# Reordered software pipeline of the sorted expert FFN across the sync, scalar and tensor queues

A Trainium2 kernel in raw Bass, reviewed for correctness before it was run.

## The reference

~~~python
import numpy as np
import jax
import jax.numpy as jnp
def _softmax(x, axis=-1):
    return jax.nn.softmax(x, axis=axis)
def _gelu(x):
    return jax.nn.gelu(x, approximate=True)
def _silu(x):
    return jax.nn.silu(x)
def _sigmoid(x):
    return jax.nn.sigmoid(x)
def _layernorm(x, axis=-1, eps=1e-05):
    m = jnp.mean(x, axis=axis, keepdims=True)
    v = jnp.var(x, axis=axis, keepdims=True)
    return (x - m) / jnp.sqrt(v + eps)
def _scatter_add(tgt, idx, src, axis=0):
    return tgt.at[idx].add(src)
def _segment_sum(src, seg, n):
    return jax.ops.segment_sum(src, seg, n)
kernel_name = 'mk_lm_tower_d1_tok_ids1024_r4_4e2a29'
def setup_inputs(seed: int=0):
    np.random.seed(seed)
    _w = jnp.asarray
    def _rec_inputs():
        import jax
        import jax.numpy as jnp
        _rk = jax.random.key(seed)
        x = jax.random.randint(jax.random.fold_in(_rk, 1), (4, 512), 0, 12564, jnp.int32)
        return x
    x = _rec_inputs()
    def _L0_tok_setup():
        import jax, jax.numpy as jnp
        import numpy as np
        VOCAB = 50257
        NUM_DIM = 256
        BATCH = 4
        SEQ = 1024
        key = jax.random.key(seed)
        k_tok, k_w, k_b = jax.random.split(key, 3)
        tokens = jax.random.randint(k_tok, (BATCH, SEQ), 0, VOCAB)
        weight = jax.random.normal(k_w, (NUM_DIM, VOCAB), dtype=jnp.float32) * 0.02
        bias = jax.random.normal(k_b, (NUM_DIM,), dtype=jnp.float32) * 0.02
        return {'tokens': tokens, 'weight': weight, 'bias': bias}
    _L0_tok_all = _L0_tok_setup()
    _L0_tok_in = {k: v for k, v in _L0_tok_all.items() if k in ('weight', 'bias')}
    del _L0_tok_all
    def _L0_attn_setup():
        import jax, jax.numpy as jnp
        import numpy as np
        B, T, C = (4, 256, 256)
        HS = 64
        H = C // HS
        D_W, D_A, D_V, D_G = (64, 64, 32, 128)
        EPS = 0.00064
        def _wkv(r, w, k, v, a, b):
            Bv, Tv, Cv = r.shape
            rs = lambda t: t.reshape(Bv, Tv, H, HS)
            r, k, v, a, b = (rs(r), rs(k), rs(v), rs(a), rs(b))
            wd = jnp.exp(-jnp.exp(rs(w)))
            def step(S, xs):
                r_, w_, k_, v_, a_, b_ = xs
                sa = jnp.einsum('bhij,bhj->bhi', S, a_)
                S = S * w_[:, :, None, :] + sa[..., None] * b_[:, :, None, :] + v_[..., None] * k_[:, :, None, :]
                y = jnp.einsum('bhij,bhj->bhi', S, r_)
                return (S, y)
            xs = tuple((jnp.swapaxes(t, 0, 1) for t in (r, wd, k, v, a, b)))
            S0 = jnp.zeros((Bv, H, HS, HS), r.dtype)
            _, ys = jax.lax.scan(step, S0, xs)
            return jnp.swapaxes(ys, 0, 1).reshape(Bv, Tv, Cv)
        def _forward(x, x_r, x_w, x_k, x_v, x_a, x_g, w0, w1, w2, a0, a1, a2, v0, v1, v2, g1, g2, k_k, k_a, r_k, Wr, Wk, Wv, Wo, ln_w, ln_b):
            Bv, Tv, Cv = x.shape
            xx = jnp.concatenate([jnp.zeros_like(x[:, :1]), x[:, :-1]], axis=1) - x
            xr = x + xx * x_r
            xw = x + xx * x_w
            xk = x + xx * x_k
            xv = x + xx * x_v
            xa = x + xx * x_a
            xg = x + xx * x_g
            r = xr @ Wr
            w = -jax.nn.softplus(-(w0 + jnp.tanh(xw @ w1) @ w2)) - 0.5
            k = xk @ Wk
            v = xv @ Wv
            v_first = jax.lax.stop_gradient(v)
            v = v + (v_first - v) * jax.nn.sigmoid(v0 + xv @ v1 @ v2)
            a = jax.nn.sigmoid(a0 + xa @ a1 @ a2)
            g = jax.nn.sigmoid(xg @ g1) @ g2
            kk = k * k_k
            kkh = kk.reshape(Bv, Tv, H, HS)
            kkh = kkh / jnp.maximum(jnp.linalg.norm(kkh, axis=-1, keepdims=True), 1e-12)
            kk = kkh.reshape(Bv, Tv, Cv)
            k = k * (1 + (a - 1) * k_a)
            y = _wkv(r, w, k, v, -kk, kk * a)
            yh = y.reshape(Bv, Tv, H, HS)
            mu = jnp.mean(yh, axis=-1, keepdims=True)
            var = jnp.var(yh, axis=-1, keepdims=True)
            y = ((yh - mu) / jnp.sqrt(var + EPS)).reshape(Bv, Tv, Cv) * ln_w + ln_b
            rt = (r.reshape(Bv, Tv, H, HS) * k.reshape(Bv, Tv, H, HS) * r_k).sum(-1, keepdims=True) * v.reshape(Bv, Tv, H, HS)
            y = y + rt.reshape(Bv, Tv, Cv)
            return y * g @ Wo
        key = jax.random.key(seed)
        ks = jax.random.split(key, 28)
        it = iter(range(28))
        n = lambda shape, std: jax.random.normal(ks[next(it)], shape, jnp.float32) * std
        s = C ** (-0.5)
        return {'x': n((B, T, C), 1.0), 'x_r': n((1, 1, C), 0.01), 'x_w': n((1, 1, C), 0.01), 'x_k': n((1, 1, C), 0.01), 'x_v': n((1, 1, C), 0.01), 'x_a': n((1, 1, C), 0.01), 'x_g': n((1, 1, C), 0.01), 'w0': n((1, 1, C), 0.02), 'w1': n((C, D_W), 0.04), 'w2': n((D_W, C), 0.04), 'a0': n((1, 1, C), 0.02), 'a1': n((C, D_A), 0.04), 'a2': n((D_A, C), 0.04), 'v0': n((1, 1, C), 0.02), 'v1': n((C, D_V), 0.04), 'v2': n((D_V, C), 0.04), 'g1': n((C, D_G), 0.04), 'g2': n((D_G, C), 0.04), 'k_k': n((1, 1, C), 0.02), 'k_a': n((1, 1, C), 0.02), 'r_k': n((H, HS), 0.1) + 0.1 * jnp.arange(H, dtype=jnp.float32)[:, None], 'Wr': n((C, C), s), 'Wk': n((C, C), s), 'Wv': n((C, C), s), 'Wo': n((C, C), s), 'ln_w': jnp.ones((C,), jnp.float32), 'ln_b': jnp.zeros((C,), jnp.float32)}
    _L0_attn_all = _L0_attn_setup()
    _L0_attn_in = {k: v for k, v in _L0_attn_all.items() if k in ('x_r', 'x_w', 'x_k', 'x_v', 'x_a', 'x_g', 'w0', 'w1', 'w2', 'a0', 'a1', 'a2', 'v0', 'v1', 'v2', 'g1', 'g2', 'k_k', 'k_a', 'r_k', 'Wr', 'Wk', 'Wv', 'Wo', 'ln_w', 'ln_b')}
    del _L0_attn_all
    def _L0_ffn_setup():
        import jax, jax.numpy as jnp
        import numpy as np
        B, T, E, C, H, G = (2, 512, 8, 256, 512, 16)
        key = jax.random.key(seed)
        ks = jax.random.split(key, 7)
        return {'hidden_states': jax.random.normal(ks[0], (B, T, C), jnp.float32), 'w_red': jax.random.normal(ks[1], (C, G), jnp.float32) * 0.02, 'wg': jax.random.normal(ks[2], (E, G), jnp.float32), 'W1': jax.random.normal(ks[3], (E, C, H), jnp.float32) * 0.02, 'b1': jax.random.normal(ks[4], (E, H), jnp.float32) * 0.02, 'W2': jax.random.normal(ks[5], (E, H, C), jnp.float32) * 0.02, 'b2': jax.random.normal(ks[6], (E, C), jnp.float32) * 0.02}
    _L0_ffn_all = _L0_ffn_setup()
    _L0_ffn_in = {k: v for k, v in _L0_ffn_all.items() if k in ('w_red', 'wg', 'W1', 'b1', 'W2', 'b2')}
    del _L0_ffn_all
    return {'x': x, 'L0_tok_weight': _L0_tok_in['weight'], 'L0_tok_bias': _L0_tok_in['bias'], 'L0_attn_x_r': _L0_attn_in['x_r'], 'L0_attn_x_w': _L0_attn_in['x_w'], 'L0_attn_x_k': _L0_attn_in['x_k'], 'L0_attn_x_v': _L0_attn_in['x_v'], 'L0_attn_x_a': _L0_attn_in['x_a'], 'L0_attn_x_g': _L0_attn_in['x_g'], 'L0_attn_w0': _L0_attn_in['w0'], 'L0_attn_w1': _L0_attn_in['w1'], 'L0_attn_w2': _L0_attn_in['w2'], 'L0_attn_a0': _L0_attn_in['a0'], 'L0_attn_a1': _L0_attn_in['a1'], 'L0_attn_a2': _L0_attn_in['a2'], 'L0_attn_v0': _L0_attn_in['v0'], 'L0_attn_v1': _L0_attn_in['v1'], 'L0_attn_v2': _L0_attn_in['v2'], 'L0_attn_g1': _L0_attn_in['g1'], 'L0_attn_g2': _L0_attn_in['g2'], 'L0_attn_k_k': _L0_attn_in['k_k'], 'L0_attn_k_a': _L0_attn_in['k_a'], 'L0_attn_r_k': _L0_attn_in['r_k'], 'L0_attn_Wr': _L0_attn_in['Wr'], 'L0_attn_Wk': _L0_attn_in['Wk'], 'L0_attn_Wv': _L0_attn_in['Wv'], 'L0_attn_Wo': _L0_attn_in['Wo'], 'L0_attn_ln_w': _L0_attn_in['ln_w'], 'L0_attn_ln_b': _L0_attn_in['ln_b'], 'L0_ffn_w_red': _L0_ffn_in['w_red'], 'L0_ffn_wg': _L0_ffn_in['wg'], 'L0_ffn_W1': _L0_ffn_in['W1'], 'L0_ffn_b1': _L0_ffn_in['b1'], 'L0_ffn_W2': _L0_ffn_in['W2'], 'L0_ffn_b2': _L0_ffn_in['b2']}
def reference(x, L0_tok_weight, L0_tok_bias, L0_attn_x_r, L0_attn_x_w, L0_attn_x_k, L0_attn_x_v, L0_attn_x_a, L0_attn_x_g, L0_attn_w0, L0_attn_w1, L0_attn_w2, L0_attn_a0, L0_attn_a1, L0_attn_a2, L0_attn_v0, L0_attn_v1, L0_attn_v2, L0_attn_g1, L0_attn_g2, L0_attn_k_k, L0_attn_k_a, L0_attn_r_k, L0_attn_Wr, L0_attn_Wk, L0_attn_Wv, L0_attn_Wo, L0_attn_ln_w, L0_attn_ln_b, L0_ffn_w_red, L0_ffn_wg, L0_ffn_W1, L0_ffn_b1, L0_ffn_W2, L0_ffn_b2):
    import jax
    import jax.numpy as jnp
    def _L0_tok_ref(tokens, weight, bias):
        import jax, jax.numpy as jnp
        import numpy as np
        VOCAB = 50257
        NUM_DIM = 256
        BATCH = 4
        SEQ = 1024
        table = weight.T
        return jnp.take(table, tokens, axis=0) + bias
    def _L0_attn_ref(x, x_r, x_w, x_k, x_v, x_a, x_g, w0, w1, w2, a0, a1, a2, v0, v1, v2, g1, g2, k_k, k_a, r_k, Wr, Wk, Wv, Wo, ln_w, ln_b):
        import jax, jax.numpy as jnp
        import numpy as np
        B, T, C = (4, 256, 256)
        HS = 64
        H = C // HS
        D_W, D_A, D_V, D_G = (64, 64, 32, 128)
        EPS = 0.00064
        def _wkv(r, w, k, v, a, b):
            Bv, Tv, Cv = r.shape
            rs = lambda t: t.reshape(Bv, Tv, H, HS)
            r, k, v, a, b = (rs(r), rs(k), rs(v), rs(a), rs(b))
            wd = jnp.exp(-jnp.exp(rs(w)))
            def step(S, xs):
                r_, w_, k_, v_, a_, b_ = xs
                sa = jnp.einsum('bhij,bhj->bhi', S, a_)
                S = S * w_[:, :, None, :] + sa[..., None] * b_[:, :, None, :] + v_[..., None] * k_[:, :, None, :]
                y = jnp.einsum('bhij,bhj->bhi', S, r_)
                return (S, y)
            xs = tuple((jnp.swapaxes(t, 0, 1) for t in (r, wd, k, v, a, b)))
            S0 = jnp.zeros((Bv, H, HS, HS), r.dtype)
            _, ys = jax.lax.scan(step, S0, xs)
            return jnp.swapaxes(ys, 0, 1).reshape(Bv, Tv, Cv)
        def _forward(x, x_r, x_w, x_k, x_v, x_a, x_g, w0, w1, w2, a0, a1, a2, v0, v1, v2, g1, g2, k_k, k_a, r_k, Wr, Wk, Wv, Wo, ln_w, ln_b):
            Bv, Tv, Cv = x.shape
            xx = jnp.concatenate([jnp.zeros_like(x[:, :1]), x[:, :-1]], axis=1) - x
            xr = x + xx * x_r
            xw = x + xx * x_w
            xk = x + xx * x_k
            xv = x + xx * x_v
            xa = x + xx * x_a
            xg = x + xx * x_g
            r = xr @ Wr
            w = -jax.nn.softplus(-(w0 + jnp.tanh(xw @ w1) @ w2)) - 0.5
            k = xk @ Wk
            v = xv @ Wv
            v_first = jax.lax.stop_gradient(v)
            v = v + (v_first - v) * jax.nn.sigmoid(v0 + xv @ v1 @ v2)
            a = jax.nn.sigmoid(a0 + xa @ a1 @ a2)
            g = jax.nn.sigmoid(xg @ g1) @ g2
            kk = k * k_k
            kkh = kk.reshape(Bv, Tv, H, HS)
            kkh = kkh / jnp.maximum(jnp.linalg.norm(kkh, axis=-1, keepdims=True), 1e-12)
            kk = kkh.reshape(Bv, Tv, Cv)
            k = k * (1 + (a - 1) * k_a)
            y = _wkv(r, w, k, v, -kk, kk * a)
            yh = y.reshape(Bv, Tv, H, HS)
            mu = jnp.mean(yh, axis=-1, keepdims=True)
            var = jnp.var(yh, axis=-1, keepdims=True)
            y = ((yh - mu) / jnp.sqrt(var + EPS)).reshape(Bv, Tv, Cv) * ln_w + ln_b
            rt = (r.reshape(Bv, Tv, H, HS) * k.reshape(Bv, Tv, H, HS) * r_k).sum(-1, keepdims=True) * v.reshape(Bv, Tv, H, HS)
            y = y + rt.reshape(Bv, Tv, Cv)
            return y * g @ Wo
        return _forward(x, x_r, x_w, x_k, x_v, x_a, x_g, w0, w1, w2, a0, a1, a2, v0, v1, v2, g1, g2, k_k, k_a, r_k, Wr, Wk, Wv, Wo, ln_w, ln_b)
    def _L0_ffn_ref(hidden_states, w_red, wg, W1, b1, W2, b2):
        import jax, jax.numpy as jnp
        import numpy as np
        B, T, E, C, H, G = (2, 512, 8, 256, 512, 16)
        b, t, c = hidden_states.shape
        x = hidden_states.reshape(-1, c)
        x_red = x @ w_red
        wg_n = wg / jnp.maximum(jnp.linalg.norm(wg, axis=1, keepdims=True), 0.0001)
        logits = x_red @ wg_n.T
        gates = jax.nn.softmax(logits, axis=1)
        scores = jnp.max(gates, axis=1)
        idx = jnp.argmax(gates, axis=1)
        h = jnp.einsum('nc,ech->neh', x, W1) + b1[None]
        h = jnp.take_along_axis(h, idx[:, None, None], axis=1)[:, 0, :]
        h = jax.nn.gelu(h, approximate=False)
        o = jnp.einsum('nh,ehc->nec', h, W2) + b2[None]
        o = jnp.take_along_axis(o, idx[:, None, None], axis=1)[:, 0, :]
        o = o * scores[:, None]
        return o.reshape(b, t, c)
    h = _L0_tok_ref(x, L0_tok_weight, L0_tok_bias)
    h = h + _L0_attn_ref(_layernorm(h, axis=-1), L0_attn_x_r, L0_attn_x_w, L0_attn_x_k, L0_attn_x_v, L0_attn_x_a, L0_attn_x_g, L0_attn_w0, L0_attn_w1, L0_attn_w2, L0_attn_a0, L0_attn_a1, L0_attn_a2, L0_attn_v0, L0_attn_v1, L0_attn_v2, L0_attn_g1, L0_attn_g2, L0_attn_k_k, L0_attn_k_a, L0_attn_r_k, L0_attn_Wr, L0_attn_Wk, L0_attn_Wv, L0_attn_Wo, L0_attn_ln_w, L0_attn_ln_b)
    h = h + _L0_ffn_ref(_layernorm(h, axis=-1), L0_ffn_w_red, L0_ffn_wg, L0_ffn_W1, L0_ffn_b1, L0_ffn_W2, L0_ffn_b2)
    return h
_drawn_inputs = setup_inputs
def setup_inputs(seed=0):
    import zlib
    import numpy as np
    out = dict(_drawn_inputs(seed))
    spreads = {'L0_attn_ln_w': (1.0, 0.2), 'L0_attn_ln_b': (0.0, 0.1)}
    factors = {'L0_attn_x_r': 4.498,
     'L0_attn_x_w': 200.0,
     'L0_attn_x_k': 5.493,
     'L0_attn_x_v': 6.302,
     'L0_attn_x_a': 35.297,
     'L0_attn_x_g': 8.0,
     'L0_attn_w0': 8.0,
     'L0_attn_a0': 180.963,
     'L0_attn_a1': 8.0,
     'L0_attn_a2': 8.0,
     'L0_attn_k_a': 4.886,
     'L0_ffn_b1': 33.272,
     'L0_ffn_b2': 8.0}
    for name, (base, spread) in spreads.items():
        noise = np.random.default_rng([zlib.crc32(name.encode()), seed]).standard_normal(out[name].shape)
        drawn = base * np.exp(spread * noise) if base else spread * noise
        out[name] = jnp.asarray(drawn.astype(out[name].dtype))
    for name, factor in factors.items():
        out[name] = (out[name] * factor).astype(out[name].dtype)
    return out
~~~

## The kernel before

This version passed the check below.

Parts that the change does not touch are left out, as marked.

~~~python
from contextlib import ExitStack
import concourse.bass as bass
from concourse import mybir
F32 = mybir.dt.float32
U32 = mybir.dt.uint32
ALU = mybir.AluOpType
ACT = mybir.ActivationFunctionType
AX = mybir.AxisListType
B, T, C = 4, 512, 256
H, HS = 4, 64
L = 32
TILES = T // L
CH = 2
SLABS = TILES // CH
BLK = CH * B
NT = BLK * L
UN = 2 * CH * 2
E, HID, G = 8, 512, 16
HC = HID // 128
FT = 4
FN = FT * 128
ROUTE = """wgsq wgmax wginv lg2 topi topf count scan_t more start tiles end base passed start2 place place2 place3 owner owner2 esum""".split()
SORTED = TILES + E
DECAY = -0.6065306597126334
LN_EPS, GN_EPS = 1e-5, 0.00064
LIFT = 20
LN2 = 0.6931471805599453
ORDER = """Q.start P.k O.mean P.r Q.X0 P.v Q.T0 P.vd O.var P.lw Q.X1 P.vg Q.T1 P.vgate O.z1 P.la P.w Q.X2 O.z2 P.lg P.a Q.T2
P.vbd F.xn P.g O.out0 Q.X3 P.norm Q.T3 Q.W0 F.xT P.decay O.out1 O.add Q.A0 P.tok0 P.tok1 P.key Q.S0 P.vcmp P.ar Q.W1 P.rt P.kbd
Q.A1 P.bonus P.tok2 P.tok3 P.bbd Q.S1 P.tok4 P.tok5 P.M F.xx P.ve Q.yT P.masks""".split()
AHEAD = {"O": -1, "Q": 0, "P": 1, "F": 2}
VECS = ["x_r", "x_w", "x_k", "x_v", "x_a", "x_g", "w0", "a0", "v0", "k_k", "k_a", "r_k", "ln_w", "ln_b"]
CONSTS = [("ident", 128), ("ones_bd", 128), ("mean_bd", 128), ("strict_bd", 128), ("upto", 2 * L), ("pairs", L),
          ("eye", L), ("low", 4 * L), ("half", 2), ("iota", E),
          ("blocks", 128), ("before", 128), ("tile_rows", TILES), ("tile_no", SORTED)]
def after(step):
    return ROUTE.index(step) + 1
def build(nc, table, tokens, tok_bias, cvec, consts, W, w1, w2, a1, a2, v1, v2, g1, g2, w_red, wg, W1, b1, W2, b2, sorted_x, sorted_o, out):
    ctx = ExitStack()
    with ctx:
        def sem(name):
            return ctx.enter_context(nc.semaphore(name))
        at = [0]
        WORDS = 52000
        arena = ctx.enter_context(nc.sbuf_tensor("arena", [128, WORDS], F32))
# ... lines 46 to 125 left out
        count, upto_t, start_t = carve(E, TILES), carve(E, TILES), carve(E, TILES)
        more, tiles_e, end_e, base_e = carve(E, TILES), carve(E), carve(E), carve(E)
        place_e, place_f = carve(TILES, E), carve(TILES)
        place = carve(TILES).bitcast(U32)
        passed, owner_f = carve(SORTED, E), carve(SORTED)
        owner = carve(SORTED).bitcast(U32)
        x_s = [carve(C) for _ in range(2)]
        x_sT = [carve(2, 128) for _ in range(2)]
        h_pre = [carve(HID) for _ in range(2)]
        h_act = [carve(HID) for _ in range(2)]
        hT = [carve(HC, 128) for _ in range(2)]
        o_s = [carve(C) for _ in range(2)]
        back = carve(TILES, C)
        ps = ctx.enter_context(nc.psum_tensor("ps", [128, 8, 512], F32))
# ... lines 140 to 144 left out
        masks_ok pairs_ok u0_ok x_ps x_ok t_ps t_ok u_ok ubd_ok
        w_ps_c w_ok_c sa_ps sa_ok sabd_ok s_ps y_ps s_sum s_ok sbd_ok yT_ok mean_ps yd_ok ysq_ok var_ps ysd_ok
        lny_ok ve_ok yz1 yz2 yz3 z_ok o_ps slab_ok
        stats2_ok mom2_ok sd2_ok rstd2_ok xn2_ok xT2_ps xT2_ok red_ps red_ok  wgsum_ok wgsd_ok   wgn_ok
        wgT_ps wgT_ok lg2_ps  topv_ok   onehot_ok dif_ok exp_ok  score_ok picked_ok
        pT_ps pT_ok b2_ps b2_ok zero_ok cleared ffn_set wexp_in tot_ps
                place_u    owner_u
        scattered xs_in0 xs_in1 xsT_ps xsT_ok h_ps pre_ok act_ok hT_ps hT_ok o2_ps o2_ok o_out0 o_out1 back_in0 back_in1 back_in2 back_in3 final_ok out_done""".split()
        s = {n: sem(n) for n in names}
        block = ctx.enter_context(nc.Block())
        def unit(p, c, b):
            return (p * CH + c) * 2 + b // 2
        UPDATES = ["Q.start", "Q.T0", "Q.T1", "Q.T2", "Q.T3"]
        def pipeline(engine, emit):
            def partly(turn):
                for step in ORDER:
                    slab = turn + AHEAD[step[0]]
                    if 0 <= slab < SLABS:
                        emit(step, slab, slab % 2)
            for turn in (-2, -1, 0):
                partly(turn)
            with engine.Fori(0, SLABS // 2 - 2) as j:
                for turn in (1, 2):
                    for step in ORDER:
                        ahead = turn + AHEAD[step[0]]
                        emit(step, 2 * j + ahead, ahead % 2)
            for turn in range(SLABS - 3, SLABS + 1):
                partly(turn)
        @block.sync
        def _(sp):
            at_c = 0
            for name, width in CONSTS:
                sp.dma_start(cst[name], consts[:, at_c:at_c + width]).then_inc(s["consts_in"], 16)
                at_c += width
            sp.dma_start(cv, cvec[:, :]).then_inc(s["consts_in"], 16)
            sp.dma_start(bias_rows, tok_bias[:, :]).then_inc(s["consts_in"], 16)
            for n, key in enumerate("rkvo"):
                sp.dma_start(w_sb[key], W[n]).then_inc(s["weights_in"], 16)
            for dst, src in ((w1_sb, w1), (a1_sb, a1), (v1_sb, v1), (g1_sb, g1)):
                sp.dma_start(dst, src[:, :, :]).then_inc(s["weights_in"], 16)
            sp.wait_ge(s["zero_ok"], 1)
            sp.dma_start(sorted_x.rearrange("(q p) c -> p q c", p=128),
                         zero_row.unsqueeze(1).broadcast_to([128, SORTED, C])).then_inc(s["cleared"], 16)
            for dst, src, rows in ((w2_sb, w2, 64), (a2_sb, a2, 64), (v2_sb, v2, 32), (g2_sb, g2, 128)):
                sp.dma_start(dst[0:rows, :], src[:, :]).then_inc(s["weights_in"], 16)
            sp.wait_ge(s["slab_ok"], SLABS + 1)
            sp.dma_start(wred_sb, w_red[:, :, :]).then_inc(s["ffn_in"], 16)
            sp.dma_start(wg_sb[0:E, :], wg[:, :]).then_inc(s["ffn_in"], 16)
            sp.dma_start(b2_sb[0:E, :], b2[:, :]).then_inc(s["ffn_in"], 16)
            for e in range(E):
                sp.dma_start(W1_sb[:, e * 2 * HID:(e + 1) * 2 * HID], W1[e]).then_inc(s["wexp_in"], 16)
                sp.dma_start(W2_sb[:, e * HC * C:(e + 1) * HC * C], W2[e]).then_inc(s["wexp_in"], 16)
            sp.dma_start(b1_sb, b1[:, :]).then_inc(s["wexp_in"], 16)
            sp.wait_ge(s["scattered"], 16 * TILES)
            for q in range(2):
                sp.dma_start(x_s[q], sorted_x[q * 128:(q + 1) * 128, :]).then_inc(s[f"xs_in{q}"], 16)
            with sp.Fori(0, SORTED // 2 - 1) as j:
                for b in range(2):
                    q = 2 * j + b
                    sp.wait_ge(s["xsT_ps"], q + 1)
                    sp.dma_start(x_s[b], sorted_x[bass.ds((q + 2) * 128, 128), :]).then_inc(s[f"xs_in{b}"], 16)
                for b in range(2):
                    q = 2 * j + b
                    sp.wait_ge(s["o2_ok"], q + 1)
                    sp.dma_start(sorted_o[bass.ds(q * 128, 128), :], o_s[b]).then_inc(s[f"o_out{b}"], 16)
            for b in range(2):
                q = SORTED - 2 + b
                sp.wait_ge(s["o2_ok"], q + 1)
                sp.dma_start(sorted_o[q * 128:(q + 1) * 128, :], o_s[b]).then_inc(s[f"o_out{b}"], 16)
            for t in range(TILES):
                sp.wait_ge(s["final_ok"], t + 1)
                sp.dma_start(out[t], res[:, t, :]).then_inc(s["out_done"], 16)
            sp.wait_ge(s["out_done"], 16 * TILES)
        @block.gpsimd
        def _(pool):
            pool.dma_start(ids, tokens[:, :]).then_inc(s["ids_in"], 16)
            pool.wait_ge(s["ids_in"], 16)
            for t in range(TILES):
                pool.indirect_dma_start(out=res[:, t, :], out_offset=None, in_=table[:, :],
                                        in_offset=bass.IndirectOffsetOnAxis(ap=ids[:, t:t + 1], axis=0)
                                        ).then_inc(s["rows_in"], 16)
            def emit(step, i, par):
                n = i + 1
                if step == "P.vd":
                    pool.wait_ge(s["v_ok"], n)
                    if not (isinstance(i, int) and i == 0):
                        pool.wait_ge(s["vbd_ok"], i)
                        pool.wait_ge(s["rtv_ok"], i)
                        pool.wait_ge(s["ubd2_ok"], 5 * i - 3)
                    nc.gpsimd.tensor_tensor(v2nd, v, v, ALU.subtract).then_inc(s["vd_ok"], 1)
                elif step == "P.vgate":
                    pool.wait_ge(s["vd_ok"], n)
                    if not (isinstance(i, int) and i == 0):
                        pool.wait_ge(s["ubd2_ok"], 5 * i - 2)
                    pool.wait_ge(s["vg_ok"], n)
                    nc.gpsimd.tensor_tensor(v2nd, v2nd, vgate, ALU.mult).then_inc(s["vs_ok"], 1)
                    pool.wait_ge(s["vs_ok"], n)
                    nc.gpsimd.tensor_tensor(v2nd, v2nd, v, ALU.add).then_inc(s["v2_ok"], 1)
                elif step in ("Q.start", "Q.T0", "Q.T1", "Q.T2", "Q.T3"):
                    lvl = UPDATES.index(step)
                    last_slab = isinstance(i, int) and i == SLABS - 1
                    if lvl == 0:
                        pool.wait_ge(s["v2_ok"], n)
                    elif lvl == 2 and not last_slab:
                        pool.wait_ge(s["vd_ok"], n + 1)
                    elif lvl == 3 and not last_slab:
                        pool.wait_ge(s["v2_ok"], n + 1)
                    if lvl:
                        pool.wait_ge(s["u_ok"], 4 * i + lvl)
                    else:
                        pool.wait_ge(s["u0_ok"], n)
                    low = slice(64, 128)
                    nc.gpsimd.tensor_tensor(u_bd[low, :, 64:128].rearrange("p u (q t) -> p u q t", q=2),
                                            (u_c if lvl else u_0[par])[low].unsqueeze(2).broadcast_to([64, UN, 2, L]),
                                            cst["blocks"][low, 64:128].rearrange("p (q t) -> p q t", q=2).unsqueeze(1)
                                            .broadcast_to([64, UN, 2, L]), ALU.mult).then_inc(s["ubd2_ok"], 1)
            pool.wait_ge(s["zeroed"], 1)
            pool.wait_ge(s["consts_in"], 16 * (len(CONSTS) + 2))
            pipeline(pool, emit)
            pool.wait_ge(s["ubd2_ok"], 5 * SLABS)
            pool.wait_ge(s["cleared"], 16)
            pool.wait_ge(s["place_u"], 1)
            pool.wait_ge(s["xn2_ok"], TILES)
            for t in range(TILES):
                pool.indirect_dma_start(out=sorted_x[:, :], out_offset=bass.IndirectOffsetOnAxis(ap=place[:, t:t + 1], axis=0),
                                        in_=xn2[:, t, :], in_offset=None).then_inc(s["scattered"], 16)
            for b in range(2):
                pool.wait_ge(s[f"o_out{b}"], 16 * (SORTED // 2))
            for t in range(TILES):
                pool.indirect_dma_start(out=back[:, t, :], out_offset=None, in_=sorted_o[:, :],
                                        in_offset=bass.IndirectOffsetOnAxis(ap=place[:, t:t + 1], axis=0)
                                        ).then_inc(s[f"back_in{t // FT}"], 16)
        @block.scalar
        def _(act):
# ... lines 279 to 295 left out
            def emit(step, i, par):
# ... lines 297 to 326 left out
                elif step == "P.g":
                    if not (isinstance(i, int) and i == 0):
                        act.wait_ge(s["z_ok"], i)
                    copy2(gate[par], 3, "g_ps", "g_ok", n)
# ... lines 331 to 351 left out
                elif step in UPDATES:
                    lvl = UPDATES.index(step)
                    if lvl:
                        act.wait_ge(s["u_ok"], 4 * i + lvl)
                    else:
                        act.wait_ge(s["u0_ok"], n)
                    for q in (0, 1):
                        rows = slice(32 * q, 32 * q + 32)
                        last = nc.scalar.copy(u_bd[rows, :, L * q:L * q + L], (u_c if lvl else u_0[par])[rows])
                    last.then_inc(s["ubd_ok"], 1)
                elif step[:3] == "Q.W":
                    act.wait_ge(s["w_ps_c"], 2 * i + int(step[3]) + 1)
                    nc.scalar.copy(w_s, ps[:, 4, 0:256].rearrange("p (u t) -> p u t", u=4)).then_inc(s["w_ok_c"], 1)
                elif step[:3] == "Q.A":
                    act.wait_ge(s["sa_ok"], 2 * i + int(step[3]) + 1)
                    for h in range(2):
                        last = nc.scalar.activation(sa_bd[:, :, HS * h:HS * h + HS], ps[:, 5, 0:256].rearrange("p (u t) -> p u t", u=4),
                                                    ACT.Copy, scale=cst["half"][:, h:h + 1])
                    last.then_inc(s["sabd_ok"], 1)
                elif step[:3] == "Q.S":
                    c = int(step[3])
                    act.wait_ge(s["y_ps"], 2 * i + c + 1)
                    act.wait_ge(s["s_ok"], 2 * i + c + 1)
                    for h in range(2):
                        q = slice(64 * h, 64 * h + 64)
                        last = nc.scalar.copy(state_bd[q, :, HS * h:HS * h + HS], state[q])
                    last.then_inc(s["sbd_ok"], 1)
                elif step == "Q.yT":
                    nc.scalar.copy(yT.rearrange("p a (c x) -> p c a x", c=CH),
                                   ps[:, 7, :].rearrange("p (c a x) -> p c a x", c=CH, a=2)).then_inc(s["yT_ok"], 1)
                elif step == "P.ve":
                    act.wait_ge(s["vcmp_ok"], n)
                    for e in range(2):
                        q = slice(64 * e, 64 * e + 64)
                        last = nc.scalar.copy(v_e[par][q, :, HS * e:HS * e + HS], v_cmp[par][q])
                    last.then_inc(s["ve_ok"], 1)
                elif step == "O.var":
                    act.wait_ge(s["var_ps"], n)
                    nc.scalar.activation(yinv, ps[:, 7, :].rearrange("p (a t) -> p a t", a=2), ACT.Ln, bias=eps_gn).then_inc(s["lny_ok"], 1)
                    act.wait_ge(s["lny_ok"], n)
                    nc.scalar.activation(yinv, yinv, ACT.Exp, scale=-0.5).then_inc(s["ysd_ok"], 1)
            pipeline(act, emit)
            act.wait_ge(s["mom2_ok"], 1)
            nc.scalar.activation(stdev, moments[:, :, 1], ACT.Sqrt, bias=eps_ln).then_inc(s["sd2_ok"], 1)
            act.wait_ge(s["wgsum_ok"], 1)
            nc.scalar.activation(wgs[0:E, 1:2], wgs[0:E, 0:1], ACT.Sqrt).then_inc(s["wgsd_ok"], 1)
            for t in range(0, TILES, FT):
                act.wait_ge(s["xT2_ps"], t // FT + 1)
                nc.scalar.copy(xT2[:, :, t * 128:(t + FT) * 128], ps[:, 0:2, :]).then_inc(s["xT2_ok"], 1)
            for t in range(TILES // FT):
                act.wait_ge(s["red_ps"], t + 1)
                nc.scalar.copy(red[0:G, t * FN:(t + 1) * FN], ps[0:G, 2 + t % 2, :]).then_inc(s["red_ok"], 1)
            act.wait_ge(s["dif_ok"], 1)
            nc.scalar.activation(ex, ex, ACT.Exp).then_inc(s["exp_ok"], 1)
            def copy_x(q, b):
                act.wait_ge(s["xsT_ps"], q + 1)
                if not isinstance(q, int) or q >= 2:
                    act.wait_ge(s["h_ps"], q - 1 if isinstance(q, int) else q + 0 - 1)
                nc.scalar.copy(x_sT[b], ps[:, b, 0:256].rearrange("p (a t) -> p a t", a=2)).then_inc(s["xsT_ok"], 1)
            def gelu_h(q, b):
                act.wait_ge(s["pre_ok"], q + 1)
                nc.scalar.activation(h_act[b], h_pre[b], ACT.Gelu).then_inc(s["act_ok"], 1)
            def copy_h(q, b):
                act.wait_ge(s["hT_ps"], q + 1)
                nc.scalar.copy(hT[b], ps[:, 4 + b, :].rearrange("p (a t) -> p a t", a=HC)).then_inc(s["hT_ok"], 1)
            copy_x(0, 0)
            gelu_h(0, 0)
            copy_x(1, 1)
            copy_h(0, 0)
            gelu_h(1, 1)
            with act.Fori(0, SORTED // 2 - 1) as j:
                for b in range(2):
                    q = 2 * j + b + 1
                    copy_x(q + 1, b)
                    copy_h(q, 1 - b)
                    gelu_h(q + 1, b)
            copy_h(SORTED - 1, 1)
        @block.vector
        def _(dve):
            V = nc.vector
            V.memset(zero_row, 0.0).then_inc(s["zero_ok"], 1)
            V.memset(eps_ln, LN_EPS)
            V.memset(lift, 0.5 * LIFT * LN2).then_inc(s["z_ok"], 1)
            V.memset(eps_gn, GN_EPS).then_inc(s["slab_ok"], 1)
            V.memset(scan_keep, 1.0)
            V.memset(state, 0.0)
            V.memset(state_bd, 0.0)
            V.memset(xT, 0.0)
            for par in range(2):
                V.memset(prod[par], 1.0)
            for buf in (a_bd[0], a_bd[1], v_e[0], v_e[1], sa_e, b_bd, k_bd, v_bd, u_bd):
                last = V.memset(buf, 0.0)
            last.then_inc(s["zeroed"], 1)
            dve.wait_ge(s["zeroed"], 1)
            V.memset(scan_keep.rearrange("p (b t) -> p b t", t=L)[:, :, 0:1], 0.0).then_inc(s["zeroed"], 1)
            dve.wait_ge(s["zeroed"], 2)
            dve.wait_ge(s["consts_in"], 16 * (len(CONSTS) + 2))
            dve.wait_ge(s["rows_in"], 16 * TILES)
            for t in range(TILES):
                V.tensor_tensor(res[:, t, :], res[:, t, :], bias_rows, ALU.add).then_inc(s["biased"], 1)
            for t in range(TILES):
                dve.wait_ge(s["biased"], t + 1)
                V.bn_stats(stats[:, t, :], res[:, t, :]).then_inc(s["stats1_ok"], 1)
            for t in range(TILES):
                dve.wait_ge(s["stats1_ok"], t + 1)
                last = V.bn_aggr(moments[:, t, :], stats[:, t, :])
            last.then_inc(s["mom1_ok"], 1)
            dve.wait_ge(s["sd1_ok"], 1)
            V.reciprocal(rstd, stdev).then_inc(s["rstd1_ok"], 1)
            dve.wait_ge(s["rstd1_ok"], 1)
            def per_unit(mask):
                return mask.unsqueeze(1).broadcast_to([128, UN, L])
            def blocks(x):
                return x.rearrange("p a (b t) -> p a b t", b=BLK)
            def two(bank):
                return ps[:, bank, :].rearrange("p (a t) -> p a t", a=2)
            def mixed(i, j, name):
                if j >= 3:
                    dve.wait_ge(s[("k_ps", "r_ps", "lv_ps")[j - 3]], i + 1)
                for p in range(2):
                    last = V.scalar_tensor_tensor(out=mix[j % 3][:, p, :], in0=xx[:, p].rearrange("p b t -> p (b t)"),
                                                  scalar=vec[name][:, p:p + 1],
                                                  in1=xT[:, p, 1:CH + 1, :].rearrange("p c t -> p (c t)"),
                                                  op0=ALU.mult, op1=ALU.add)
                last.then_inc(s["mix_ok"], 1)
            def spread(dst, x, done):
                for h in range(2):
                    q = slice(64 * h, 64 * h + 64)
                    last = V.tensor_tensor(dst[q, :, :, L * h:L * h + L], blocks(x[q]), invp[q], ALU.mult)
                last.then_inc(s[done], 1)
            def emit(step, i, par):
                n = i + 1
                if step == "F.xn":
                    if not (isinstance(i, int) and i < 3):
                        dve.wait_ge(s["z_ok"], i - 1)
                    for c in range(CH):
                        t = i * CH + c
                        last = V.tensor_scalar(xn[:, c, :], res[:, t, :], moments[:, t, 0:1], rstd[:, bass.ds(t, 1)],
                                               ALU.subtract, ALU.mult)
                    last.then_inc(s["xn_ok"], 1)
                elif step == "F.xx":
                    dve.wait_ge(s["xT_ok"], n)
                    if not (isinstance(i, int) and i == 0):
                        dve.wait_ge(s["bbd_ok"], i)
                    xb = xT.rearrange("p a c (b t) -> p a (c b) t", t=L)
# ... lines 497 to 625 left out
                elif step == "O.add":
                    dve.wait_ge(s["o_ps"], 2 * n)
                    rows = res[:, bass.ds(i * CH, CH), :].rearrange("p t c -> p (t c)")
                    V.tensor_tensor(rows, ps[:, 6, :], rows, ALU.add).then_inc(s["slab_ok"], 1)
            pipeline(dve, emit)
# ... lines 631 to 680 left out
            dve.wait_ge(s["route"], after("scan_t"))
            V.tensor_tensor(more, cst["tile_rows"].unsqueeze(1).broadcast_to([128, E, TILES]),
                            upto_t[:, :, TILES - 1:TILES].broadcast_to([128, E, TILES]), ALU.is_lt).then_inc(s["route"], 1)
            V.tensor_tensor(start_t, upto_t, count, ALU.subtract).then_inc(s["route"], 1)
            dve.wait_ge(s["route"], after("more"))
            V.reduce_sum(tiles_e, more, axis=AX.X).then_inc(s["route"], 1)
            dve.wait_ge(s["route"], after("tiles"))
            V.tensor_tensor_scan(end_e, ones_sb[:, 0:E], tiles_e, 0.0, ALU.mult, ALU.add).then_inc(s["route"], 1)
            dve.wait_ge(s["route"], after("end"))
            V.tensor_tensor(base_e, end_e, tiles_e, ALU.subtract).then_inc(s["route"], 1)
            V.tensor_tensor(passed, end_e.unsqueeze(1).broadcast_to([128, SORTED, E]),
                            cst["tile_no"].unsqueeze(2).broadcast_to([128, SORTED, E]), ALU.is_le).then_inc(s["route"], 1)
            dve.wait_ge(s["route"], after("base"))
            V.scalar_tensor_tensor(out=start_t, in0=base_e.unsqueeze(2).broadcast_to([128, E, TILES]), scalar=128.0, in1=start_t,
# ... lines 695 to 724 left out
            def pre(q, b):
                e = dve.value_load(owner[0:1, bass.ds(q, 1)], min_val=0, max_val=E - 1)
                dve.wait_ge(s["h_ps"], q + 1)
                V.tensor_tensor(h_pre[b], ps[:, 2 + b, :], b1_sb[:, bass.ds(e * HID, HID)], ALU.add).then_inc(s["pre_ok"], 1)
            def result(q, b):
                dve.wait_ge(s["o2_ps"], q + 1)
                if not isinstance(q, int) or q >= 2:
                    dve.wait_ge(s[f"o_out{b}"], 16 * (q // 2) if isinstance(q, int) else (q - b) * 8)
                V.tensor_copy(o_s[b], ps[:, 6 + b, 0:C]).then_inc(s["o2_ok"], 1)
            dve.wait_ge(s["wexp_in"], 16 * (2 * E + 1))
            dve.wait_ge(s["owner_u"], 1)
# ... lines 736 to 739 left out
            result(1, 1)
            with dve.Fori(1, SORTED // 2 - 1) as j:
                for b in range(2):
                    q = 2 * j + b
                    pre(q + 1, 1 - b)
                    result(q, b)
            pre(SORTED - 1, 1)
            result(SORTED - 2, 0)
            result(SORTED - 1, 1)
            for t in range(TILES):
                dve.wait_ge(s[f"back_in{t // FT}"], 16 * FT)
# ... lines 751 to 753 left out
        def _(pe):
# ... lines 755 to 776 left out
            def emit(step, i, par):
                n = i + 1
                if step == "F.xT":
                    pe.wait_ge(s["xn_ok"], n)
                    if not (isinstance(i, int) and i == 0):
                        pe.wait_ge(s["nmax_ok"], i)
                    for p in range(2):
# ... lines 784 to 787 left out
                elif step == "P.k":
                    pe.wait_ge(s["mix_ok"], 6 * i + 1)
                    if not (isinstance(i, int) and i == 0):
                        pe.wait_ge(s["tok_ok"], 6 * i)
                    full(w_sb["k"], mix[0], 1).then_inc(s["k_ps"], 1)
                elif step == "P.r":
                    pe.wait_ge(s["mix_ok"], 6 * i + 2)
                    if not (isinstance(i, int) and i == 0):
                        pe.wait_ge(s["masks_ok"], 2 * i - 1)
                    full(w_sb["r"], mix[1], 2).then_inc(s["r_ps"], 1)
                elif step == "P.v":
                    pe.wait_ge(s["mix_ok"], 6 * i + 3)
                    if not (isinstance(i, int) and i == 0):
                        pe.wait_ge(s["masks_ok"], 2 * i)
                    full(w_sb["v"], mix[2], 3).then_inc(s["v_ps"], 1)
# ... lines 803 to 848 left out
                elif step[:5] == "P.tok":
                    j = int(step[5])
                    if j == 0:
                        pe.wait_ge(s["vbd_ok"], n)
                        pe.wait_ge(s["nmax_ok"], n)
                        pe.wait_ge(s["xT_ok"], min(n + 1, SLABS) if isinstance(n, int) else n + 1)
                    elif j == 1:
                        pe.wait_ge(s["lg_ok"], n)
                    elif j == 3:
                        pe.wait_ge(s["rtv_ok"], n)
                    else:
                        pe.wait_ge(s["tok_ok"], 6 * i + j - 1)
                        if j == 2:
# ... lines 862 to 885 left out
                elif step[:3] == "Q.W":
                    c = int(step[3])
                    if c:
                        pe.wait_ge(s["s_ok"], 2 * i + c)
                    else:
                        pe.wait_ge(s["masks_ok"], 2 * n)
                        pe.wait_ge(s["vcmp_ok"], n)
# ... lines 893 to 969 left out
            nc.tensor.transpose(ps[0:G, 4, 0:E], wgn[0:E, :], ident[0:E, 0:E]).then_inc(s["wgT_ps"], 1)
            pe.wait_ge(s["wgT_ok"], 1)
            pe.wait_ge(s["red_ok"], TILES // FT)
            for t in range(TILES):
                last = mm(ps[:, 5, t * E:(t + 1) * E], red[0:G, t * 128:(t + 1) * 128], wgT[0:G, :], start=True, stop=True)
            last.then_inc(s["lg2_ps"], 1)
            pe.wait_ge(s["onehot_ok"], 1)
            pe.wait_ge(s["wgT_ok"], 1)
            mm(ps[:, 4, 0:128], cst["before"], onehot.rearrange("p t e -> p (t e)"), start=True, stop=True)
            mm(ps[:, 4, 128:256], ones_sb, onehot.rearrange("p t e -> p (t e)"), start=True, stop=True).then_inc(s["tot_ps"], 1)
            pe.wait_ge(s["route"], after("place"))
            pe.wait_ge(s["picked_ok"], 1)
            for t in range(0, TILES, FT):
                if t:
                    pe.wait_ge(s["pT_ok"], t // FT)
                for c in range(FT):
                    last = nc.tensor.transpose(ps[0:E, 6, c * 128:(c + 1) * 128], picked[:, t + c, :], ident)
                last.then_inc(s["pT_ps"], 1)
            for t in range(TILES):
                pe.wait_ge(s["pT_ok"], t // FT + 1)
                if t >= 2:
                    pe.wait_ge(s["b2_ok"], t - 1)
                mm(ps[:, 4 + t % 2, 0:C], pickedT[0:E, t * 128:(t + 1) * 128], b2_sb[0:E, :], start=True, stop=True).then_inc(s["b2_ps"], 1)
            pe.wait_ge(s["b2_ok"], TILES)
            pe.wait_ge(s["wexp_in"], 16 * (2 * E + 1))
            def up_x(q, b):
                pe.wait_ge(s[f"xs_in{b}"], 16 * (q // 2 + 1) if isinstance(q, int) else (q - b) * 8 + 16)
                if not isinstance(q, int) or q >= 2:
                    pe.wait_ge(s["xsT_ok"], q - 1)
                for p in range(2):
                    last = nc.tensor.transpose(ps[:, b, p * 128:(p + 1) * 128], x_s[b][:, p * 128:(p + 1) * 128], ident)
                last.then_inc(s["xsT_ps"], 1)
            def up_h(q, b):
                e = pe.value_load(owner[0:1, bass.ds(q, 1)], min_val=0, max_val=E - 1)
                pe.wait_ge(s["xsT_ok"], q + 1)
                if not isinstance(q, int) or q >= 2:
                    pe.wait_ge(s["pre_ok"], q - 1)
                for p in range(2):
                    last = mm(ps[:, 2 + b, :], x_sT[b][:, p, :], W1_sb[:, bass.ds(e * (2 * HID) + p * HID, HID)], start=p == 0, stop=p == 1)
                last.then_inc(s["h_ps"], 1)
            def turn_h(q, b):
                pe.wait_ge(s["act_ok"], q + 1)
                if not isinstance(q, int) or q >= 2:
                    pe.wait_ge(s["hT_ok"], q - 1)
                for m in range(HC):
                    last = nc.tensor.transpose(ps[:, 4 + b, m * 128:(m + 1) * 128], h_act[b][:, m * 128:(m + 1) * 128], ident)
                last.then_inc(s["hT_ps"], 1)
            def down_h(q, b):
                e = pe.value_load(owner[0:1, bass.ds(q, 1)], min_val=0, max_val=E - 1)
                pe.wait_ge(s["hT_ok"], q + 1)
                if not isinstance(q, int) or q >= 2:
                    pe.wait_ge(s["o2_ok"], q - 1)
                for m in range(HC):
                    last = mm(ps[:, 6 + b, 0:C], hT[b][:, m, :], W2_sb[:, bass.ds(e * (HC * C) + m * C, C)], start=m == 0, stop=m == HC - 1)
                last.then_inc(s["o2_ps"], 1)
            pe.wait_ge(s["owner_u"], 1)
            up_x(0, 0)
            up_h(0, 0)
            up_x(1, 1)
            up_h(1, 1)
            turn_h(0, 0)
            down_h(0, 0)
            with pe.Fori(0, SORTED // 2 - 1) as j:
                for b in range(2):
                    q = 2 * j + b + 1
                    up_x(q + 1, b)
                    up_h(q + 1, b)
                    turn_h(q, 1 - b)
                    down_h(q, 1 - b)
            turn_h(SORTED - 1, 1)
            down_h(SORTED - 1, 1)
def kernel(**inputs):
    import numpy as np
    import concourse.bacc as bacc
    from concourse.bass_utils import run_bass_kernel_spmd
    a = {name: np.asarray(value) for name, value in inputs.items()}
    P = "L0_attn_"
    def two(w):
        return np.ascontiguousarray(w.reshape(2, 128, -1).transpose(1, 0, 2))
    row = np.arange(128)
    t = row % L
    col = np.arange(L)
    f = np.float32
    bd64 = (row[:, None] // 64 == row[None, :] // 64).astype(f)
    strict = (t[:, None] < col[None, :]).astype(f)
    low = [((t[:, None] // w == col[None, :] // w) & (t[:, None] % w >= w // 2) & (col[None, :] % w < w // 2)).astype(f)
           for w in (4, 8, 16, 32)]
    made = {
        "ident": np.eye(128, dtype=f), "ones_bd": bd64, "mean_bd": bd64 / f(HS),
        "strict_bd": ((row[:, None] // L == row[None, :] // L) & (t[:, None] < row[None, :] % L)).astype(f),
        "upto": np.concatenate([((t[:, None] <= col[None, :]) & (row[:, None] // 64 == e)).astype(f) for e in range(2)], axis=1),
        "pairs": strict * (t[:, None] // 2 == col[None, :] // 2).astype(f),
        "eye": (t[:, None] == col[None, :]).astype(f),
        "low": np.concatenate(low, axis=1),
        "half": (row[:, None] // L % 2 == np.arange(2)[None, :]).astype(f),
        "blocks": (row[:, None] // L == row[None, :] // L).astype(f),
        "before": (row[:, None] < row[None, :]).astype(f),
        "tile_rows": np.broadcast_to(128 * np.arange(TILES, dtype=f), (128, TILES)),
        "tile_no": np.broadcast_to(np.arange(SORTED, dtype=f), (128, SORTED)),
        "iota": np.broadcast_to(np.arange(E, dtype=f), (128, E)),
    }
    arrays = {
        "table": np.ascontiguousarray(a["L0_tok_weight"].T),
        "tokens": np.ascontiguousarray(a["x"].reshape(B, TILES, L).transpose(0, 2, 1).reshape(128, TILES)).view(np.uint32),
        "tok_bias": np.ascontiguousarray(np.broadcast_to(a["L0_tok_bias"], (128, C))),
        "cvec": np.ascontiguousarray(np.concatenate([a[P + v].reshape(2, 128).T for v in VECS], axis=1)),
        "consts": np.ascontiguousarray(np.concatenate([made[name] for name, _ in CONSTS], axis=1)),
        "W": np.stack([two(a[P + "W" + c]) for c in "rkvo"]),
        "w1": two(a[P + "w1"]), "w2": a[P + "w2"], "a1": two(a[P + "a1"]), "a2": a[P + "a2"],
        "v1": two(a[P + "v1"]), "v2": a[P + "v2"], "g1": two(a[P + "g1"]), "g2": a[P + "g2"],
        "w_red": two(a["L0_ffn_w_red"]), "wg": a["L0_ffn_wg"],
        "W1": np.ascontiguousarray(a["L0_ffn_W1"].reshape(E, 2, 128, HID).transpose(0, 2, 1, 3)),
        "b1": np.ascontiguousarray(np.broadcast_to(a["L0_ffn_b1"].reshape(1, E * HID), (128, E * HID))),
        "W2": np.ascontiguousarray(a["L0_ffn_W2"].reshape(E, HC, 128, C).transpose(0, 2, 1, 3)),
        "b2": a["L0_ffn_b2"],
    }
    arrays = {name: np.ascontiguousarray(value) for name, value in arrays.items()}
    nc = bacc.Bacc("TRN2", target_bir_lowering=False, num_devices=1)
    args = [nc.dram_tensor(name, value.shape, mybir.dt.from_np(value.dtype), kind="ExternalInput").ap()
            for name, value in arrays.items()]
    args += [nc.dram_tensor(name, (SORTED * 128, C), F32, kind="Internal").ap() for name in ("sorted_x", "sorted_o")]
    args.append(nc.dram_tensor("out", (TILES, 128, C), F32, kind="ExternalOutput").ap())
    build(nc, *args)
    got = run_bass_kernel_spmd(nc, [arrays], core_ids=[0]).results[0]["out"]
    return np.ascontiguousarray(np.asarray(got).reshape(TILES, B, L, C).transpose(1, 0, 2, 3).reshape(B, T, C))
~~~

## The change

The expert phase walks 24 sorted row tiles through load, transpose, up-projection, GELU, transpose, down-projection and store. The change gives each engine one repeating per-tile body: the tensor engine does `turn_h(q)`, `up_h(q + 1)`, `up_x(q + 2)`, `down_h(q)`, and the scalar engine does `copy_h(q)`, `copy_x(q + 2)`, `gelu_h(q + 1)`. Input transposes therefore run two tiles ahead, and useful matmuls fill the wait for `hT`. The sync queue alternates a load with a store from four tiles earlier.

~~~diff
--- before.py
+++ after.py
@@ -197,21 +197,22 @@
             sp.dma_start(b1_sb, b1[:, :]).then_inc(s["wexp_in"], 16)
             sp.wait_ge(s["scattered"], 16 * TILES)
             for q in range(2):
                 sp.dma_start(x_s[q], sorted_x[q * 128:(q + 1) * 128, :]).then_inc(s[f"xs_in{q}"], 16)
-            with sp.Fori(0, SORTED // 2 - 1) as j:
+            def load(q, b):
+                sp.wait_ge(s["xsT_ps"], q - 1)
+                sp.dma_start(x_s[b], sorted_x[bass.ds(q * 128, 128), :]).then_inc(s[f"xs_in{b}"], 16)
+            def store(q, b):
+                sp.wait_ge(s["o2_ok"], q + 1)
+                sp.dma_start(sorted_o[bass.ds(q * 128, 128), :], o_s[b]).then_inc(s[f"o_out{b}"], 16)
+            load(2, 0)
+            load(3, 1)
+            with sp.Fori(1, SORTED // 2 - 1) as j:
                 for b in range(2):
-                    q = 2 * j + b
-                    sp.wait_ge(s["xsT_ps"], q + 1)
-                    sp.dma_start(x_s[b], sorted_x[bass.ds((q + 2) * 128, 128), :]).then_inc(s[f"xs_in{b}"], 16)
-                for b in range(2):
-                    q = 2 * j + b
-                    sp.wait_ge(s["o2_ok"], q + 1)
-                    sp.dma_start(sorted_o[bass.ds(q * 128, 128), :], o_s[b]).then_inc(s[f"o_out{b}"], 16)
-            for b in range(2):
-                q = SORTED - 2 + b
-                sp.wait_ge(s["o2_ok"], q + 1)
-                sp.dma_start(sorted_o[q * 128:(q + 1) * 128, :], o_s[b]).then_inc(s[f"o_out{b}"], 16)
+                    load(2 * j + b + 2, b)
+                    store(2 * j + b - 2, b)
+            for q in range(SORTED - 4, SORTED):
+                store(q, q % 2)
             for t in range(TILES):
                 sp.wait_ge(s["final_ok"], t + 1)
                 sp.dma_start(out[t], res[:, t, :]).then_inc(s["out_done"], 16)
             sp.wait_ge(s["out_done"], 16 * TILES)
@@ -405,28 +406,32 @@
             nc.scalar.activation(ex, ex, ACT.Exp).then_inc(s["exp_ok"], 1)
             def copy_x(q, b):
                 act.wait_ge(s["xsT_ps"], q + 1)
                 if not isinstance(q, int) or q >= 2:
-                    act.wait_ge(s["h_ps"], q - 1 if isinstance(q, int) else q + 0 - 1)
+                    act.wait_ge(s["h_ps"], q - 1)
                 nc.scalar.copy(x_sT[b], ps[:, b, 0:256].rearrange("p (a t) -> p a t", a=2)).then_inc(s["xsT_ok"], 1)
             def gelu_h(q, b):
                 act.wait_ge(s["pre_ok"], q + 1)
                 nc.scalar.activation(h_act[b], h_pre[b], ACT.Gelu).then_inc(s["act_ok"], 1)
             def copy_h(q, b):
                 act.wait_ge(s["hT_ps"], q + 1)
                 nc.scalar.copy(hT[b], ps[:, 4 + b, :].rearrange("p (a t) -> p a t", a=HC)).then_inc(s["hT_ok"], 1)
+            def act_tile(q, b, more=2):
+                copy_h(q, b)
+                if more == 2:
+                    copy_x(q + 2, b)
+                if more:
+                    gelu_h(q + 1, 1 - b)
             copy_x(0, 0)
+            copy_x(1, 1)
             gelu_h(0, 0)
-            copy_x(1, 1)
-            copy_h(0, 0)
-            gelu_h(1, 1)
-            with act.Fori(0, SORTED // 2 - 1) as j:
+            act_tile(0, 0)
+            act_tile(1, 1)
+            with act.Fori(1, SORTED // 2 - 1) as j:
                 for b in range(2):
-                    q = 2 * j + b + 1
-                    copy_x(q + 1, b)
-                    copy_h(q, 1 - b)
-                    gelu_h(q + 1, b)
-            copy_h(SORTED - 1, 1)
+                    act_tile(2 * j + b, b)
+            act_tile(SORTED - 2, 0, 1)
+            act_tile(SORTED - 1, 1, 0)
         @block.vector
         def _(dve):
             V = nc.vector
             V.memset(zero_row, 0.0).then_inc(s["zero_ok"], 1)
@@ -1022,23 +1027,25 @@
                 for m in range(HC):
                     last = mm(ps[:, 6 + b, 0:C], hT[b][:, m, :], W2_sb[:, bass.ds(e * (HC * C) + m * C, C)], start=m == 0, stop=m == HC - 1)
                 last.then_inc(s["o2_ps"], 1)
             pe.wait_ge(s["owner_u"], 1)
+            def pe_tile(q, b, more=2):
+                turn_h(q, b)
+                if more:
+                    up_h(q + 1, 1 - b)
+                if more == 2:
+                    up_x(q + 2, b)
+                down_h(q, b)
             up_x(0, 0)
+            up_x(1, 1)
             up_h(0, 0)
-            up_x(1, 1)
-            up_h(1, 1)
-            turn_h(0, 0)
-            down_h(0, 0)
-            with pe.Fori(0, SORTED // 2 - 1) as j:
+            pe_tile(0, 0)
+            pe_tile(1, 1)
+            with pe.Fori(1, SORTED // 2 - 1) as j:
                 for b in range(2):
-                    q = 2 * j + b + 1
-                    up_x(q + 1, b)
-                    up_h(q + 1, b)
-                    turn_h(q, 1 - b)
-                    down_h(q, 1 - b)
-            turn_h(SORTED - 1, 1)
-            down_h(SORTED - 1, 1)
+                    pe_tile(2 * j + b, b)
+            pe_tile(SORTED - 2, 0, 1)
+            pe_tile(SORTED - 1, 1, 0)
 def kernel(**inputs):
     import numpy as np
     import concourse.bacc as bacc
     from concourse.bass_utils import run_bass_kernel_spmd
~~~

## The check

The check is the build for the chip, then a run in the instruction-level simulator with its race detector on. The run must end, and the outputs must be finite and agree with the reference within bounds. The ways it can end:

A. it passes
B. a data race: two accesses to the same memory (SBUF, PSUM or DRAM) that nothing orders, a PSUM bank conflict among them
C. a semaphore race: a wait that different increments can meet, or an increment or clear that is not ordered with a wait and can change what the wait sees
D. deadlock or hang: instructions wait on each other for ever, whether the build finds the cycle, the simulator stops, or the run times out
E. NaN or inf turns up in an output or on the way
F. wrong values: finite, but they differ from the reference by more than the check allows
G. a read of memory that was never written or still holds another tile's data, or an access out of bounds
H. the build refuses the kernel: no space, an operand or instruction that the hardware rules do not allow, or a check of the builder such as low-precision accumulation
I. the chip stops the program with an error

## The review, before the run

`SORTED` is 24, so each `Fori(1, SORTED // 2 - 1)` runs j = 1..10.

**Trip counts.**
- Sync loads 0, 1, 2, 3, then `2 * j + b + 2` = 4..23. It stores `2 * j + b - 2` = 0..19, then 20..23. Each `o_out` ends at 16·12, which is what the gpsimd queue waits for.
- PE: `pe_tile` covers 0, 1, 2..21, 22, 23. `up_h` covers 0 and then 1..23. `up_x` covers 0, 1 and then 2..23.
- ACT: `copy_h` covers 0..23. `copy_x` covers 0, 1, 2..23. `gelu_h` covers 0 and then 1..23. The `more` values 1 and 0 trim exactly the missing successors.

**Buffers whose ordering is only implied** (the riskiest group, since the reorder could have broken it).
- `h_pre`: `pre(q+1)` overwrites what `gelu_h(q-1)` read, and `pre` never waits on `act_ok`. PE now runs `turn_h(q)`, which waits `act_ok >= q+1`, before `up_h(q+1)`, and `pre(q+1)` waits for that matmul through `h_ps`. Ordered.
- `h_act`: `gelu_h(q+1)` overwrites what `turn_h(q-1)` read. ACT runs `copy_h(q)` first, which waits `hT_ps >= q+1`. Ordered.
- `hT`: `copy_h(q)` overwrites what `down_h(q-2)` read. `turn_h(q)` follows `down_h(q-2)` on PE. The Trainium skill, "TensorE: Matmul & The Clock Gate", states that matmuls complete in program order, so `hT_ps` covers it.

**Buffers with direct waits.**
- `x_sT`: `copy_x(q+2)` waits `h_ps >= q+1`, so `up_h(q)` is done. Dropping `+ 0` changes nothing.
- `x_s`: `load(q)` waits `xsT_ps >= q-1`, so tile q-2 has been transposed.
- `o_s`: `result(q)` waits for store q-2 through `o_out`.

**PSUM.** Banks 0/1 wait on `xsT_ok >= q-1`, 2/3 on `pre_ok >= q-1`, 4/5 on `hT_ok >= q-1`, and 6/7 on `o2_ok >= q-1`. Each is the reader two tiles back. Moving `up_x(1, 1)` ahead of `up_h(0, 0)` touches bank 1. Its last shown earlier reader is the `xT2` copy, which precedes the `red` copies on ACT, and PE already waited `red_ok >= 4`. The two-matmul and four-matmul accumulation groups remain contiguous within their banks.

**DMA semaphores.** `xs_in{b}` has one load in flight, because load q+2 needs `xsT_ps >= q+1`, and that transpose waited for load q. In the loop, `up_x(q+2)` waits for (2j+2)·8+16 = 16(j+2), which is correct. `o_out{b}` also has one store in flight, through `result`. This is the one-semaphore-per-slot discipline of the Trainium skill's "DMA: Bandwidth & Descriptors".

**Deadlock.**
- Start: `up_x(0)`, `up_x(1)` and `up_h(0)` lead to `pre(0)`, `gelu_h(0)`, `turn_h(0)`. `up_h(1)` needs `copy_x(1)`, which now precedes `gelu_h(0)`. `up_x(2)` needs load 2, which waits only for `xsT_ps >= 1`.
- Steady state: `down_h(q)` needs `copy_h(q)`, which precedes `copy_x(q+2)` on ACT. `copy_x(q+2)` needs `up_x(q+2)`, issued before `down_h(q)`. `gelu_h(q+1)` needs `up_h(q+1)`, issued earlier still.
- Sync: load q+2 sits behind store q-3. That store needs `down_h(q-3)`, which PE issues before `up_x(q+2)`. Store q sits behind load q+4, which needs `up_x(q+2)` from `pe_tile(q)`, well before `result(q+2)` wants the store.
- DVE: the loop is `pre(q+1)`, then `result(q)`. PE issues `up_h(q+1)` before `down_h(q)`. The four hidden lines must hold pre 0, 1, 2 and result 0, and each order that worked before still works.

**Numerics and data.** The arithmetic and expert indices are unchanged. All 24 tiles of `sorted_x` are cleared before the scatter. The parameter `more` shadows the routing buffer only inside the helpers.

**Least trusted place.** It is `store(2 * j + b - 2, b)`: a dynamic DRAM offset with a negative constant, `bass.ds(q * 128, 128)`. With j starting at 1 the row start lies in 0..19·128, inside the tensor. Constant `bass.ds` arguments are already used elsewhere.

Chances: A 91%, B 2%, C 1%, D 2%, E 0.5%, F 1%, G 0.5%, H 1.5%, I 0.5%.

Forecast: A.

## The result

The version passed the check.

## Which parts matter

Each of these was run through the same check:

- the change without its part at lines 201 to 213 (from `with sp.Fori(0, SORTED // 2 - 1) as j:`) of the kernel before: passed the check
- the change without its part at lines 409 to 409 (from `act.wait_ge(s["h_ps"], q - 1 if isinstance(q, int) else q + 0 - 1)`) of the kernel before: passed the check
- the change without its part at lines 417 to 428 (from `copy_x(0, 0)`) of the kernel before: passed the check

## Why

`SORTED` is `TILES + E` = 16 + 8 = 24. Every loop of the new phase runs j = 1..10, and every stage still covers tiles 0..23 once. The arithmetic is unchanged, so the risk lay mainly in order.

**Buffers without a direct wait.**
- `h_pre`: `pre(q + 1)` overwrites what `gelu_h(q - 1)` read. `up_h(q + 1, 1 - b)` follows `turn_h(q, b)`, which waits `act_ok` >= q + 1, and `pre(q + 1)` waits for that `up_h`.
- The vector loop gives a second path. `pre(q + 1, 1 - b)` stands after the previous tile's `result`, whose `o2_ps` already depends on `gelu_h(q - 1)`.
- `h_act`: `gelu_h(q + 1)` stands after `copy_h(q)`, which waits `hT_ps` >= q + 1. That is past the transposes of tile q - 1.
- `hT`: `copy_h(q)` waits for `turn_h(q)`, which follows `down_h(q - 2)` on the tensor queue.

**Scalar order against tensor order.** In `act_tile`, `copy_x(q + 2, b)` stands before `gelu_h(q + 1, 1 - b)`. In `pe_tile`, `up_x(q + 2, b)` stands before the next tile's `turn_h`. The two agree.
- A slip would be to transpose only one tile ahead, with `up_x(q + 1)` after `turn_h(q)`.
- On the scalar queue `copy_x(q + 1)` comes first and `gelu_h(q)` behind it. On the tensor queue `turn_h(q)` comes first and `up_x(q + 1)` behind it.
- `copy_x(q + 1)` would wait for `up_x(q + 1)`, and `turn_h(q)` would wait for `gelu_h(q)`. That is a deadlock (not run).
- The run with the old scalar order passed. So the new scalar order is not needed to pass this check with the new tensor order.

**Sync queue.** Each trip does `load(2 * j + b + 2, b)` and then `store(2 * j + b - 2, b)`, so the store trails its load by four tiles. The lag has a limit on each side.
- Too early: suppose store m + 1 stood before load m + 3. In `pe_tile(m + 1)`, `up_x(m + 3)` stands before `down_h(m + 1)`. The store would wait for that `down_h`, and `up_x(m + 3)` would wait for the load behind the store. That deadlocks (not run).
- Too late: suppose store q - 2 stood after load q + 6. On the vector queue `result(q)` stands before `pre(q + 2)`; on the tensor queue `turn_h(q + 2)` stands before `up_x(q + 4)`. The load waits for `up_x(q + 4)`, `turn_h(q + 2)` waits through `gelu_h(q + 2)` for `pre(q + 2)`, and `result(q)` waits for the store. That also deadlocks (not run).
- In the version shown, store q - 2 follows load q + 2, inside both limits. The run with the old sync loop passed too, so that order also lies inside them.

**Semaphore counts.** `load(q)` waits `xsT_ps` >= q - 1. The transpose of tile q - 2, and so its load, has finished before that parity's `xs_in` rises again. `result` waits for the store of tile q - 2, so each `o_out` semaphore has one store in flight. Each ends at 16 · 12, which the gpsimd queue waits for.

**PSUM.** From tile 2 on, each reuse waits for the reader two tiles back: `xsT_ok`, `pre_ok`, `hT_ok`, or `o2_ok` at q - 1. The matmul groups stay unbroken inside their banks. A threshold of q - 2 in `up_x` would no longer state the wait for bank b's last copy; by reading, `up_h(q - 1)` ahead of it on the tensor queue waits `xsT_ok` >= q and would still cover that reuse (not run).

**The small part.** `q - 1` equals `q + 0 - 1`. The run without that part passed, as it should.

**What stays open.** No run keeps the old tensor order with the new scalar and sync orders. No run removes a wait, so none shows which are redundant. Parts of the kernel are left out above, including four lines of the vector prologue.

## On a chip

Nothing shown says whether the new order is faster on a chip, or whether it runs cleanly there. The page "PSUM — Partial Sum Buffer" of the Trainium skill says that two engines meeting in one bank and quadrant raise an error and damage data; the code's semaphore waits guard against that, but no chip run is shown.

## The review in hindsight

The review was right. The deciding step was to list `h_pre`, `h_act` and `hT`, which have no direct wait for their last reader, and to find the chain for each in the new order. The deadlock check then set the scalar, tensor, sync and vector orders against each other.

Its claim that "Dropping `+ 0` changes nothing" is borne out by the run without that part. Its store lag is counted correctly: load q + 2 does sit behind store q - 3.

Two points could be fuller. For `h_pre` it gave only the path through `turn_h`, although the vector loop's own order gives another. In the start-up argument it said that `copy_x(1)` "now precedes `gelu_h(0)`". That is true, but progress does not depend on it, since the run with the old scalar order also passed. Neither point weakens the forecast.

## What to carry to other kernels

When several in-order queues are reordered, list the buffers that no wait protects directly and find the chain again for each in the new order. Then trace the waits through all the queues together: if one queue places X before Y, check that nothing X waits for, directly or through other queues, waits for Y. Keep one semaphore per in-flight DMA slot and show that a slot's earlier transfer has completed before the next is issued. Running the change with one engine's part left out shows whether that part is needed to pass the check; here the old sync order and the old scalar order each passed.
